# A change to a kernel

A Trainium2 kernel in Tile for eight cores. Each change is traced through the code before it is run; then its result is given, and at the end why.

## The inputs

From the reference program:

~~~python
kernel_name = 'mk_xattn_ffn_d1_seqx_r8_167d5c'
~~~

The reference program's inputs, by name, type and shape, before any split over the cores:

~~~text
x: bfloat16 [32, 128, 128]
ctx_1024: bfloat16 [32, 128, 128]
L0_xattn_Wq: bfloat16 [128, 128]
L0_xattn_bq: bfloat16 [128]
L0_xattn_Wk: bfloat16 [128, 128]
L0_xattn_bk: bfloat16 [128]
L0_xattn_Wv: bfloat16 [128, 128]
L0_xattn_bv: bfloat16 [128]
L0_xattn_Wo: bfloat16 [128, 128]
L0_xattn_bo: bfloat16 [128]
L0_ffn_w_g: bfloat16 [8, 128]
L0_ffn_c_fc: bfloat16 [8, 128, 512]
L0_ffn_c_proj: bfloat16 [8, 512, 128]
~~~

## The kernel

This version passes the check below. Lines that stand in the diff are not repeated here, as marked.

~~~python
import concourse.bass as bass
import concourse.tile as tile
from concourse import mybir
from concourse.masks import make_identity, make_upper_triangular
F32 = mybir.dt.float32
I32 = mybir.dt.int32
BF = mybir.dt.bfloat16
H = mybir.dt.float16
ALU = mybir.AluOpType
ACTF = mybir.ActivationFunctionType
AX = mybir.AxisListType
ET = mybir.EngineType
NB = 4
E = 8
CAP = 1280.0
GROUPS = [list(range(8))]
RSQ8 = 8.0 ** -0.5
DEN_MAX = 1e30
def input_shard_spec():
    ax = ("core_a", "core_b", "hbm")
    return {"x": (ax, None, None), "ctx_1024": (ax, None, None)}
def kernel(tc, ins, outs):
    nc = tc.nc
    V, S, G, T = nc.vector, nc.scalar, nc.gpsimd, nc.tensor
    out = outs[0][:]
# ... lines 26 to 31 stand in the diff
        ps = es.enter_context(tc.tile_pool(name="ps", bufs=1, space=bass.MemoryType.PSUM))
# ... lines 33 to 39 stand in the diff
        cr = ins["ctx_1024"].rearrange("b p c -> p b c")
        nc.sync.dma_start(out=x[:, 0:2, :], in_=xr[:, 0:2, :])
        nc.scalar.dma_start(out=ctx[:, 0:2, :], in_=cr[:, 0:2, :])
        wts = {}
        def ldw(n, eng):
            t = cst.tile([128, 128], BF, name="w" + n)
            eng.dma_start(out=t[:], in_=ins["L0_xattn_" + n])
# ... lines 47 to 60 stand in the diff
        wg = cst.tile([8, 128], BF, name="wg")
        nc.sync.dma_start(out=wg[:], in_=ins["L0_ffn_w_g"])
        wfc = cst.tile([128, E, 512], BF, name="wfc")
# ... lines 64 to 139 stand in the diff
        x1h = cst.tile([128, NB, 128], H, name="x1h")
# ... lines 141 to 179 stand in the diff
                s = big()
                for j in (2 * jp, 2 * jp + 1):
                    r = slice(32 * j, 32 * j + 32)
                    T.matmul(out=s[:, (j % 2) * 512:(j % 2) * 512 + 512], lhsT=QT[r, b, :],
                             rhs=Km[r, b, :, :].rearrange("p m k -> p (m k)"), start=True, stop=True)
                V.tensor_reduce(out=NM[:, 2 * jp:2 * jp + 2, 0:4], in_=s[:].rearrange("p (j m k) -> p j m k", j=2, m=4),
                                axis=AX.X, op=ALU.max, negate=True)
            mt = sm(H, 1024)
            T.transpose(out=mt[:, 0:128], in_=NM[:].rearrange("p j m -> p (j m)"), identity=ident[:])
            mT = wk.tile([128, 128], H, name="mT")
            V.tensor_copy(out=mT[:], in_=mt[:, 0:128])
            for jp in range(2):
                s = big()
                for m in range(4):
                    for j in (2 * jp, 2 * jp + 1):
                        r = slice(32 * j, 32 * j + 32)
                        o = s[:, (j % 2) * 512 + m * 128:(j % 2) * 512 + m * 128 + 128]
                        T.matmul(out=o, lhsT=Km[r, b, m, :], rhs=QT[r, b, :], start=True, stop=False)
# ... lines 198 to 225 stand in the diff
                T.matmul(out=pl[:, i * 8:i * 8 + 8], lhsT=tv[:, i, :], rhs=wgT[:], start=True, stop=True)
# ... lines 227 to 250 stand in the diff
                    o = pr[:, (2 * hb + i) * 16:(2 * hb + i) * 16 + 16]
# ... lines 252 to 257 stand in the diff
            S.activation(out=ex[:], in_=d[:], func=ACTF.Exp)
            p = wk.tile([128, NB, 2], F32, name="pp")
# ... lines 260 to 267 stand in the diff
            off = wk.tile([128, 16], F32, name="off")
            V.tensor_reduce(out=off[:], in_=pm[:], axis=AX.X, op=ALU.add)
# ... lines 270 to 342 stand in the diff
            for bb in range(2):
                G.affine_select(out=perm[:, i, bb, :], in_=perm[:, i, bb, :], pattern=[[-2, 128]],
                                compare_op=ALU.not_equal, fill=1.0, base=128 * bb - i, channel_multiplier=1)
        ltc = cst.tile([128, 8, 8], F32, name="ltc")
        G.memset(ltc[:], 1.0)
        G.affine_select(out=ltc[:], in_=ltc[:], pattern=[[1, 8], [-1, 8]], compare_op=ALU.is_gt, fill=0.0, base=0,
                        channel_multiplier=0)
# ... lines 350 to 378 stand in the diff
~~~

## The check

Each version is built for the chip and then run in the instruction-level simulator with its race detector on. The run must end, and the outputs must be finite and agree with the reference within bounds. A version can fail by a data race, a semaphore race, a deadlock, NaN or inf, wrong values, a read of memory that it has not written, or a refusal by the build. The simulator fills memory that was never written with NaN and refuses most reads of bytes that still belong to an earlier tile. Tile gives a tile its slot at its first write; tiles of one tag take their slots in the order in which the code first writes them, while other ready work may be reordered; a deadlock over slots is found when the kernel is built. The race detector takes semaphore waits and drains, with what follows from them, as order. Queue order serves between TensorE's matmuls and transposes, except in the row-tile case below; on another engine it does not order a compute instruction's write after an earlier compute instruction's read, whatever the distance. It also counts as data races, when nothing orders them, two engines on one PSUM bank and 32-partition quadrant, reads included; two matmuls from different row tiles of one tiling mode into one bank and quadrant; and two Pool instructions in which different Q7 cores both read or both write the same 16 partitions, the cores being counted from each operand's start partition. A wait on an engine's compute instruction covers its earlier compute instructions. Most reads of SBUF or PSUM bytes last written under another tensor's name are refused, padding included.

## Change 1, to the kernel above

~~~diff
--- before.py
+++ after.py
@@ -26,6 +26,7 @@
     ins = {k: v[:] for k, v in ins.items()}
     from contextlib import ExitStack
     with ExitStack() as es:
+        es.enter_context(tc.manual_schedule(engines={ET.PE, ET.Activation, ET.DVE, ET.Pool}))
         cst = es.enter_context(tc.tile_pool(name="cst", bufs=1))
         wk = es.enter_context(tc.tile_pool(name="wk", bufs=2))
         ffp = es.enter_context(tc.tile_pool(name="ffp", bufs=3))
@@ -33,7 +34,11 @@
         def big():
             return ps.tile([128, 1024], F32, tag="big", bufs=2, name="big")
         def sm(dt=F32, cols=512):
-            return ps.tile([128, cols], dt, tag="sm", bufs=3, name="sm")
+            return ps.tile([128, cols], dt, tag="sm", bufs=1, name="sm")
+        def yd_(dt=F32, cols=512):
+            return ps.tile([128, cols], dt, tag="yd", bufs=2, name="yd")
+        def acc_(dt=F32, cols=512):
+            return ps.tile([128, cols], dt, tag="acc", bufs=1, name="acc")
         x = cst.tile([128, NB, 128], BF, name="x")
         ctx = cst.tile([128, NB, 128], BF, name="ctx")
         xr = ins["x"].rearrange("b p c -> p b c")
@@ -47,14 +52,16 @@
             wts[n] = t
         ldw("Wk", nc.scalar)
         ldw("Wq", nc.sync)
-        nc.sync.dma_start(out=x[:, 2:4, :], in_=xr[:, 2:4, :])
-        nc.scalar.dma_start(out=ctx[:, 2:4, :], in_=cr[:, 2:4, :])
         bia = {}
-        for n in ("bk", "bq", "bv"):
+        def ldb(n):
             t = cst.tile([128, 1], BF, name="b" + n)
             nc.sync.dma_start(out=t[:], in_=ins["L0_xattn_" + n].rearrange("(p o) -> p o", o=1))
             bia[n] = t
+        ldb("bq")
+        nc.sync.dma_start(out=x[:, 2:4, :], in_=xr[:, 2:4, :])
+        nc.sync.dma_start(out=ctx[:, 2:4, :], in_=cr[:, 2:4, :])
         ldw("Wv", nc.sync)
+        ldb("bv")
         ldw("Wo", nc.sync)
         bo = cst.tile([128, 128], BF, name="bo")
         nc.sync.dma_start(out=bo[:], in_=ins["L0_xattn_bo"].partition_broadcast(128))
@@ -64,76 +71,82 @@
         wpj = cst.tile([128, E, 4, 128], BF, name="wpj")
         for e0 in (0, 4):
             nc.sync.dma_start(out=wfc[:, e0:e0 + 4, :], in_=ins["L0_ffn_c_fc"][e0:e0 + 4].rearrange("e c f -> c e f"))
-        for e0 in (0, 4):
             nc.sync.dma_start(
                 out=wpj[:, e0:e0 + 4, :, :],
                 in_=ins["L0_ffn_c_proj"][e0:e0 + 4].rearrange("e (p j) c -> p e j c", j=4),
             )
         identb = cst.tile([128, 128], BF, name="identb")
         make_identity(nc, identb[:])
+        mh = cst.tile([128, NB], F32, name="mh")
+        G.memset(mh[:], -0.5)
+        cmask = cst.tile([128, 4, 4, 4, 8], BF, name="cmask")
+        V.memset(cmask[:], 0.0)
+        for m in range(4):
+            V.memset(cmask[:, m, :, m, :], 1.0)
         ident = cst.tile([128, 128], H, name="ident")
         V.tensor_copy(out=ident[:], in_=identb[:])
-        mh = cst.tile([128, NB], F32, name="mh")
-        G.memset(mh[:], -0.5)
-        R = cst.tile([128, 32], F32, name="R")
-        V.tensor_reduce(out=R[:], in_=identb[:].rearrange("p (j m) -> p m j", j=4), axis=AX.X, op=ALU.add)
-        msk = cst.tile([128, 4], F32, name="msk")
-        V.tensor_reduce(out=msk[:], in_=R[:].rearrange("p (m d) -> p m d", m=4), axis=AX.X, op=ALU.add)
-        mskb = cst.tile([128, 4], BF, name="mskb")
-        V.tensor_copy(out=mskb[:], in_=msk[:])
-        vaug = cst.tile([128, NB, 16, 9], BF, name="vaug")
-        G.memset(vaug[:], 1.0)
-        def layernorm(src, nb, dst, tagp):
-            mv = wk.tile([128, nb, 2], F32, name=tagp + "mv")
-            for i in range(nb):
-                st = wk.tile([128, 6], F32, name=tagp + "st", tag=tagp + "st", bufs=2)
+        def flat(ap):
+            return ap.rearrange("p b t -> p (b t)")
+        def ln_stats(src, tag):
+            mv = cst.tile([128, 2, 2], F32, name=tag + "mv")
+            sts = []
+            for i in range(2):
+                st = cst.tile([128, 6], F32, name=f"{tag}st{i}")
                 V.bn_stats(out=st[:], in_=src[:, i, :])
-                V.bn_aggr(out=mv[:, i, :], in_=st[:])
-            rs = wk.tile([128, nb], F32, name=tagp + "rs")
+                sts.append(st)
+            for i in range(2):
+                V.bn_aggr(out=mv[:, i, :], in_=sts[i][:])
+            rs = cst.tile([128, 2], F32, name=tag + "rs")
             V.tensor_scalar_add(out=rs[:], in0=mv[:, :, 1], scalar1=1e-5)
-            G.tensor_tensor(out=rs[:], in0=rs[:], in1=mh[:, 0:nb], op=ALU.pow)
-            for i in range(nb):
+            G.tensor_tensor(out=rs[:], in0=rs[:], in1=mh[:, 0:2], op=ALU.pow)
+            return mv, rs
+        def ln_apply(src, dst, mv, rs):
+            for i in range(2):
                 V.tensor_scalar(out=dst[:, i, :], in0=src[:, i, :], scalar1=mv[:, i, 0:1], scalar2=rs[:, i:i + 1],
                                 op0=ALU.subtract, op1=ALU.mult)
-        def transposes(src, nb, dt):
-            pt = sm(dt, 1024)
-            for i in range(nb):
+        def transposes(pt, src, dt):
+            for i in range(2):
                 T.transpose(out=pt[:, i * 128:(i + 1) * 128], in_=src[:, i, :], identity=(identb if dt == BF else ident)[:])
-            return pt
         ctxT = cst.tile([128, NB, 128], BF, name="ctxT")
         xn = cst.tile([128, NB, 128], H, name="xn")
         xnT = cst.tile([128, NB, 128], H, name="xnT")
         Km = cst.tile([128, NB, 4, 128], H, name="Km")
         QT = cst.tile([128, NB, 128], H, name="QT")
-        bks = cst.tile([128, 4], F32, name="bks")
-        V.tensor_scalar(out=bks[:], in0=msk[:], scalar1=bia["bk"][:], scalar2=None, op0=ALU.mult)
-        def flat(ap):
-            return ap.rearrange("p b t -> p (b t)")
-        def qkv(hb):
-            bs = slice(2 * hb, 2 * hb + 2)
-            layernorm(x[:, bs, :], 2, xn[:, bs, :], "l1")
-            pt = transposes(ctx[:, bs, :], 2, BF)
-            S.activation(out=flat(ctxT[:, bs, :]), in_=pt[:, 0:256], func=ACTF.Copy)
-            pk = sm()
-            T.matmul(out=pk[:, 0:256], lhsT=wts["Wk"][:], rhs=flat(ctxT[:, bs, :]), start=True, stop=True)
-            pt2 = transposes(xn[:, bs, :], 2, H)
-            pkv = pk[:, 0:256].rearrange("p (b k) -> p b k", b=2)
+        Wkm = cst.tile([128, 4, 128], BF, name="Wkm")
+        vaug = cst.tile([128, NB, 16, 9], BF, name="vaug")
+        h0, h1 = slice(0, 2), slice(2, 4)
+        def kproj(b, copy):
+            pk = yd_()
             for m in range(4):
-                if m % 2 == 0:
-                    V.tensor_scalar(out=Km[:, bs, m, :], in0=pkv, scalar1=bia["bk"][:], scalar2=mskb[:, m:m + 1],
-                                    op0=ALU.add, op1=ALU.mult)
-                else:
-                    S.activation(out=Km[:, bs, m, :], in_=pkv, func=ACTF.Identity, bias=bks[:, m:m + 1],
-                                 scale=msk[:, m:m + 1])
-            V.tensor_copy(out=flat(xnT[:, bs, :]), in_=pt2[:, 0:256])
-            pq = sm()
+                T.matmul(out=pk[:, m * 128:(m + 1) * 128], lhsT=Wkm[:, m, :], rhs=ctxT[:, b, :], start=True, stop=True)
+            if copy == "act":
+                S.activation(out=Km[:, b].rearrange("p m k -> p (m k)"), in_=pk[:], func=ACTF.Copy)
+            else:
+                V.tensor_copy(out=Km[:, b].rearrange("p m k -> p (m k)"), in_=pk[:])
+        def qproj(bs):
+            pq = acc_()
             T.matmul(out=pq[:, 0:256], lhsT=wts["Wq"][:], rhs=flat(xnT[:, bs, :]), start=True, stop=True)
-            V.tensor_scalar(out=flat(QT[:, bs, :]), in0=pq[:, 0:256], scalar1=bia["bq"][:], scalar2=None, op0=ALU.add)
+            return pq
+        def vproj(bs):
             pv = sm()
             for i in range(2):
-                T.matmul(out=pv[:, i * 128:(i + 1) * 128], lhsT=ctxT[:, 2 * hb + i, :], rhs=wts["Wv"][:],
-                         start=True, stop=True)
+                T.matmul(out=pv[:, i * 128:(i + 1) * 128], lhsT=ctxT[:, bs.start + i, :], rhs=wts["Wv"][:], start=True, stop=True)
             V.tensor_copy(out=vaug[:, bs, :, 0:8], in_=pv[:, 0:256].rearrange("p (b h d) -> p b h d", b=2, h=16))
+        st0 = ln_stats(x[:, h0, :], "l10")
+        pt = sm(BF, 1024)
+        transposes(pt, ctx[:, h0, :], BF)
+        S.activation(out=flat(ctxT[:, h0, :]), in_=pt[:, 0:256], func=ACTF.Copy)
+        V.tensor_tensor(out=Wkm[:], in0=wts["Wk"][:].unsqueeze(1).to_broadcast([128, 4, 128]),
+                        in1=cmask[:].rearrange("p m j n d -> p m (j n d)"), op=ALU.mult)
+        kproj(0, "act")
+        kproj(1, "act")
+        ln_apply(x[:, h0, :], xn[:, h0, :], *st0)
+        ptx = sm(H, 1024)
+        transposes(ptx, xn[:, h0, :], H)
+        V.tensor_copy(out=flat(xnT[:, h0, :]), in_=ptx[:, 0:256])
+        pq = qproj(h0)
+        V.tensor_scalar(out=flat(QT[:, h0, :]), in0=pq[:, 0:256], scalar1=bia["bq"][:], scalar2=None, op0=ALU.add)
+        G.memset(vaug[:], 1.0)
         x1 = cst.tile([128, NB, 128], F32, name="x1")
         xn2 = cst.tile([128, NB, 128], H, name="xn2")
         xn2T = cst.tile([128, NB, 128], H, name="xn2T")
@@ -141,39 +154,44 @@
         lg = cst.tile([128, NB, E], F32, name="lg")
         t8 = cst.tile([128, NB, E], F32, name="t8")
         dn = cst.tile([128, NB, 16], F32, name="dn")
-        def finish_attention(b, Et, flagged):
-            av = sm()
-            avv = av[:, 0:144].rearrange("p (h d) -> p h d", h=16)
+        Ets = {}
+        def scores(b, jp):
+            if jp == 0:
+                Ets[b] = wk.tile([128, 16, 128], BF, name="Et")
+            s = big()
+            for m in range(4):
+                for j in (2 * jp, 2 * jp + 1):
+                    r = slice(32 * j, 32 * j + 32)
+                    T.matmul(out=s[:, (j % 2) * 512 + m * 128:(j % 2) * 512 + m * 128 + 128], lhsT=Km[r, b, m, :],
+                             rhs=QT[r, b, :], start=True, stop=True)
+            S.activation(out=Ets[b][:, 8 * jp:8 * jp + 8, :], in_=s[:].rearrange("p (h q) -> p h q", h=8),
+                         func=ACTF.Exp, scale=RSQ8)
+        cns, cTs = {}, {}
+        def av(b, flagged=True):
+            a = yd_()
+            avv = a[:, 0:144].rearrange("p (h d) -> p h d", h=16)
             for h in range(16):
-                T.matmul(out=avv[:, h, :], lhsT=Et[:, h, :], rhs=vaug[:, b, h, :], start=True, stop=True)
+                T.matmul(out=avv[:, h, :], lhsT=Ets[b][:, h, :], rhs=vaug[:, b, h, :], start=True, stop=True)
             ri = wk.tile([128, 16], F32, name="ri")
             V.reciprocal(out=ri[:], in_=avv[:, :, 8])
+            cn = wk.tile([128, 128], H, name="cn")
+            cns[b] = cn
+            V.tensor_tensor(out=cn[:].rearrange("p (h d) -> p h d", h=16), in0=avv[:, :, 0:8],
+                            in1=ri[:].unsqueeze(2).to_broadcast([128, 16, 8]), op=ALU.mult)
             if flagged:
                 V.tensor_tensor(out=dn[:, b, :], in0=avv[:, :, 8], in1=ri[:], op=ALU.max)
-            cn = wk.tile([128, 128], H, name="cn")
-            V.tensor_tensor(out=cn[:].rearrange("p (h d) -> p h d", h=16), in0=avv[:, :, 0:8],
-                            in1=ri[:].unsqueeze(2).to_broadcast([128, 16, 8]), op=ALU.mult)
+        def ctr(b):
             ct = sm(H, 1024)
-            T.transpose(out=ct[:, 0:128], in_=cn[:], identity=ident[:])
+            T.transpose(out=ct[:, 0:128], in_=cns[b][:], identity=ident[:])
             cT = wk.tile([128, 128], H, name="cT")
+            cTs[b] = cT
             V.tensor_scalar(out=cT[:], in0=ct[:, 0:128], scalar1=bia["bv"][:], scalar2=None, op0=ALU.add)
+        def wo_(b):
             po = sm()
-            T.matmul(out=po[:, 0:128], lhsT=cT[:], rhs=wts["Wo"][:], start=True, stop=True)
+            T.matmul(out=po[:, 0:128], lhsT=cTs[b][:], rhs=wts["Wo"][:], start=True, stop=True)
             V.tensor_tensor(out=x1[:, b, :], in0=po[:, 0:128], in1=xb[:, b, :], op=ALU.add)
-        def fast_scores(b):
-            Et = wk.tile([128, 16, 128], BF, name="Et")
-            for jp in range(2):
-                s = big()
-                for m in range(4):
-                    for j in (2 * jp, 2 * jp + 1):
-                        r = slice(32 * j, 32 * j + 32)
-                        T.matmul(out=s[:, (j % 2) * 512 + m * 128:(j % 2) * 512 + m * 128 + 128], lhsT=Km[r, b, m, :],
-                                 rhs=QT[r, b, :], start=True, stop=True)
-                S.activation(out=Et[:, 8 * jp:8 * jp + 8, :], in_=s[:].rearrange("p (h q) -> p h q", h=8),
-                             func=ACTF.Exp, scale=RSQ8)
-            return Et
         def slow_attention(b):
-            Et = wk.tile([128, 16, 128], BF, name="Et")
+            Ets[b] = Et = wk.tile([128, 16, 128], BF, name="Et")
             NM = wk.tile([128, 4, 32], H, name="NM")
             V.memset(NM[:], 0.0)
             for jp in range(2):
@@ -198,28 +216,38 @@
                         T.matmul(out=o, lhsT=sel[r, m, :], rhs=mT[r, :], start=False, stop=True)
                 S.activation(out=Et[:, 8 * jp:8 * jp + 8, :], in_=s[:].rearrange("p (h q) -> p h q", h=8),
                              func=ACTF.Exp, scale=RSQ8)
-            finish_attention(b, Et, False)
-        def fallback(bs):
-            b0, n = bs[0], len(bs)
+            av(b, False)
+            ctr(b)
+            wo_(b)
+        flags = {}
+        def flag(hb):
             mx = wk.tile([128, 1], F32, name="mx")
-            V.tensor_reduce(out=mx[:], in_=dn[:, b0:b0 + n, :], axis=AX.XY, op=ALU.max)
+            V.tensor_reduce(out=mx[:], in_=dn[:, 2 * hb:2 * hb + 2, :], axis=AX.XY, op=ALU.max)
             fl = wk.tile([128, 1], H, name="fl")
             V.tensor_scalar(out=fl[:], in0=mx[:], scalar1=DEN_MAX, scalar2=None, op0=ALU.is_gt)
-            pf = sm()
+            pf = acc_()
             T.matmul(out=pf[:, 0:1], lhsT=ones[:], rhs=fl[:], start=True, stop=True)
             fi = wk.tile([128, 1], I32, name="fi")
+            flags[hb] = fi
             V.tensor_copy(out=fi[:], in_=pf[:, 0:1])
-            val = nc.values_load(fi[0:1, 0:1], engines=(ET.PE, ET.DVE, ET.Activation), min_val=0, max_val=128,
+        def fallback(hb):
+            val = nc.values_load(flags[hb][0:1, 0:1], engines=(ET.PE, ET.DVE, ET.Activation), min_val=0, max_val=128,
                                  skip_runtime_bounds_check_because="a count of at most 128 partitions, only compared")
             with tc.If(val > 0):
-                for b in bs:
+                for b in (2 * hb, 2 * hb + 1):
                     slow_attention(b)
-        def mid(hb):
+        def mid_ln(hb):
             bs = slice(2 * hb, 2 * hb + 2)
-            layernorm(x1[:, bs, :], 2, xn2[:, bs, :], "l2")
+            st = ln_stats(x1[:, bs, :], f"l2{hb}")
             G.tensor_copy(out=x1h[:, bs, :], in_=x1[:, bs, :])
-            pt = transposes(xn2[:, bs, :], 2, H)
+            ln_apply(x1[:, bs, :], xn2[:, bs, :], *st)
+        def mid_tr(hb):
+            bs = slice(2 * hb, 2 * hb + 2)
+            pt = sm(H, 1024)
+            transposes(pt, xn2[:, bs, :], H)
             V.tensor_copy(out=flat(xn2T[:, bs, :]), in_=pt[:, 0:256])
+        def mid_lg(hb):
+            bs = slice(2 * hb, 2 * hb + 2)
             pl = sm()
             tv = flat(xn2T[:, bs, :]).rearrange("p (t i) -> p i t", i=2)
             for i in range(2):
@@ -227,24 +255,26 @@
             V.tensor_copy(out=lg[:, bs, :].rearrange("p b e -> p (b e)"), in_=pl[:, 0:16])
             for i in range(2):
                 V.max(out=t8[:, 2 * hb + i, :], in_=lg[:, 2 * hb + i, :])
+            V.tensor_tensor(out=oh[:, bs, 0, :], in0=lg[:, bs, :], in1=t8[:, bs, 0:1].to_broadcast([128, 2, E]), op=ALU.is_equal)
+            ge = wk.tile([128, 2, E], H, name="ge")
+            V.tensor_tensor(out=ge[:], in0=lg[:, bs, :], in1=t8[:, bs, 1:2].to_broadcast([128, 2, E]), op=ALU.is_ge)
+            V.tensor_tensor(out=oh[:, bs, 1, :], in0=ge[:], in1=oh[:, bs, 0, :], op=ALU.subtract)
         oh = cst.tile([128, NB, 2, E], H, name="oh")
         w = cst.tile([128, NB, E], F32, name="w")
-        def route():
-            V.tensor_tensor(out=oh[:, :, 0, :], in0=lg[:], in1=t8[:, :, 0:1].to_broadcast([128, NB, E]), op=ALU.is_equal)
-            ge = wk.tile([128, NB, E], H, name="ge")
-            V.tensor_tensor(out=ge[:], in0=lg[:], in1=t8[:, :, 1:2].to_broadcast([128, NB, E]), op=ALU.is_ge)
-            V.tensor_tensor(out=oh[:, :, 1, :], in0=ge[:], in1=oh[:, :, 0, :], op=ALU.subtract)
-            ohf = [oh[:, t].rearrange("p k e -> p (k e)") for t in range(NB)]
+        ohf = [oh[:, t].rearrange("p k e -> p (k e)") for t in range(NB)]
+        ec = cst.tile([128, 8, 16], F32, name="ec")
+        rt = {}
+        def counts():
             pc = sm()
             for t in range(NB):
                 T.matmul(out=pc[:, 0:16], lhsT=ones[:], rhs=ohf[t], start=(t == 0), stop=(t == NB - 1))
             cnt = cst.tile([128, 16], F32, name="cnt")
             V.tensor_copy(out=cnt[:], in_=pc[:, 0:16])
-            ec = cst.tile([128, 8, 16], F32, name="ec")
             with tc.collective(replica_groups=GROUPS, shared_outs=[ec[:]], sems=1) as cc:
                 (recv,) = cc.sems
                 inc = cc.remote_dma_broadcast_einops(ec[:], cnt[:], remote_sem=recv, repeat="R p f -> S p R f")
                 cc.wait_inc(recv, inc, acquire=[ec[:]])
+        def local_route():
             pr = sm()
             for hb in range(2):
                 for i in range(2):
@@ -252,6 +282,8 @@
                     mats = [(ones, t) for t in range(2 * hb)] + [(ut, 2 * hb), (ut if i else us, 2 * hb + 1)]
                     for n, (l, t) in enumerate(mats):
                         T.matmul(out=o, lhsT=l[:], rhs=ohf[t], start=(n == 0), stop=(n == len(mats) - 1))
+            rk = cst.tile([128, NB, 16], F32, name="rk")
+            V.tensor_copy(out=rk[:].rearrange("p b k -> p (b k)"), in_=pr[:, 0:64])
             d = wk.tile([128, NB], F32, name="dd")
             V.tensor_tensor(out=d[:], in0=t8[:, :, 1], in1=t8[:, :, 0], op=ALU.subtract)
             ex = wk.tile([128, NB], F32, name="ex")
@@ -260,8 +292,11 @@
             V.tensor_scalar(out=d[:], in0=ex[:], scalar1=1.0, scalar2=None, op0=ALU.add)
             V.reciprocal(out=p[:, :, 0], in_=d[:])
             V.tensor_tensor(out=p[:, :, 1], in0=ex[:], in1=p[:, :, 0], op=ALU.mult)
-            wo = wk.tile([128, NB, 2, E], F32, name="wo")
+            wo = cst.tile([128, NB, 2, E], F32, name="wo")
             V.tensor_tensor(out=wo[:], in0=oh[:], in1=p[:].unsqueeze(3).to_broadcast([128, NB, 2, E]), op=ALU.mult)
+            rt.update(rk=rk, wo=wo)
+        def global_route():
+            rk, wo = rt["rk"], rt["wo"]
             pm = wk.tile([128, 16, 8], F32, name="pm")
             V.tensor_tensor(out=pm[:], in0=ec[:].rearrange("p r k -> p k r"), in1=lt[:].unsqueeze(1).to_broadcast([128, 16, 8]),
                             op=ALU.mult)
@@ -270,73 +305,105 @@
             tot = wk.tile([128, 8], F32, name="tot")
             V.tensor_reduce(out=tot[:], in_=ec[:, :, 0:8].rearrange("p r k -> p k r"), axis=AX.X, op=ALU.add)
             V.tensor_tensor(out=off[:, 8:16], in0=off[:, 8:16], in1=tot[:], op=ALU.add)
-            rk = wk.tile([128, NB, 16], F32, name="rk")
-            V.tensor_tensor(out=rk[:], in0=pr[:, 0:64].rearrange("p (b k) -> p b k", b=NB),
-                            in1=off[:].unsqueeze(1).to_broadcast([128, NB, 16]), op=ALU.add)
+            V.tensor_tensor(out=rk[:], in0=rk[:], in1=off[:].unsqueeze(1).to_broadcast([128, NB, 16]), op=ALU.add)
             V.scalar_tensor_tensor(out=rk[:], in0=rk[:], scalar=CAP, in1=wo[:].rearrange("p b k e -> p b (k e)"),
                                    op0=ALU.is_le, op1=ALU.mult)
             V.tensor_tensor(out=w[:], in0=rk[:, :, 0:8], in1=rk[:, :, 8:16], op=ALU.add)
-        A = [[None] * E for _ in range(2)]
+        A, rs_ = {}, {}
         def up(hb, e):
             h = big()
             for j in range(4):
                 T.matmul(out=h[:, j * 256:(j + 1) * 256], lhsT=wfc[:, e, j::4], rhs=flat(xn2T[:, 2 * hb:2 * hb + 2, :]),
                          start=True, stop=True)
             r = ffp.tile([128, 1024], BF, name="r")
+            rs_[hb, e] = r
             S.activation(out=r[:], in_=h[:], func=ACTF.Relu)
+        def sq(hb, e, eng):
             a = cst.tile([128, 4, 256], BF, name=f"A{hb}{e}")
-            A[hb][e] = a
-            eng = G if e % 4 == 3 else V
-            eng.tensor_tensor(out=a[:].rearrange("p j t -> p (j t)"), in0=r[:], in1=r[:], op=ALU.mult)
-        accs = [None, None]
-        yds = {}
+            A[hb, e] = a
+            eng.tensor_tensor(out=a[:].rearrange("p j t -> p (j t)"), in0=rs_[hb, e][:], in1=rs_[hb, e][:], op=ALU.mult)
+        accs, yds, scs = {}, {}, {}
         def down(hb, e):
             if e % 2 == 0:
-                yds[hb] = sm()
-            yd = yds[hb]
+                yds[hb, e // 2] = yd_()
+            yd = yds[hb, e // 2]
             for i in range(2):
                 c0 = ((e % 2) * 2 + i) * 128
                 for j in range(4):
-                    T.matmul(out=yd[:, c0:c0 + 128], lhsT=A[hb][e][:, j, i::2], rhs=wpj[:, e, j, :],
+                    T.matmul(out=yd[:, c0:c0 + 128], lhsT=A[hb, e][:, j, i::2], rhs=wpj[:, e, j, :],
                              start=(j == 0), stop=(j == 3))
-            if e % 2 == 0:
-                return
+        def scale(hb, q):
             bs = slice(2 * hb, 2 * hb + 2)
             sc = ffp.tile([128, 2, 2, 128], BF, name="sc")
-            V.tensor_tensor(out=sc[:], in0=yd[:].rearrange("p (e b c) -> p e b c", e=2, b=2),
-                            in1=w[:, bs, e - 1:e + 1].rearrange("p b e -> p e b").unsqueeze(3).to_broadcast([128, 2, 2, 128]),
+            scs[hb, q] = sc
+            V.tensor_tensor(out=sc[:], in0=yds[hb, q][:].rearrange("p (e b c) -> p e b c", e=2, b=2),
+                            in1=w[:, bs, 2 * q:2 * q + 2].rearrange("p b e -> p e b").unsqueeze(3).to_broadcast([128, 2, 2, 128]),
                             op=ALU.mult)
-            if e == 1:
-                acc = ps.tile([128, 256], F32, tag="acc", bufs=1, name="acc")
-                accs[hb] = acc
-                for i in range(2):
-                    for bb in range(2):
-                        T.matmul(out=acc[:, i * 128:(i + 1) * 128], lhsT=perm[:, i, bb, :], rhs=x1h[:, 2 * hb + bb, :],
-                                 start=(i == 0 and bb == 0), stop=False, skip_group_check=True)
-            for q in range(2):
-                T.matmul(out=accs[hb][:], lhsT=identb[:], rhs=sc[:, q].rearrange("p b c -> p (b c)"),
-                         start=False, stop=(e == E - 1 and q == 1), skip_group_check=True)
+        def acc_init(hb):
+            accs[hb] = acc = acc_()
+            for i in range(2):
+                for bb in range(2):
+                    T.matmul(out=acc[:, i * 128:(i + 1) * 128], lhsT=perm[:, i, bb, :], rhs=x1h[:, 2 * hb + bb, :],
+                             start=(i == 0 and bb == 0), stop=False, skip_group_check=True)
+        def accum(hb, q):
+            for z in range(2):
+                T.matmul(out=accs[hb][:, 0:256], lhsT=identb[:], rhs=scs[hb, q][:, z].rearrange("p b c -> p (b c)"),
+                         start=False, stop=(q == 3 and z == 1), skip_group_check=True)
         every = [cst.tile([128, 8, 256], BF, name=f"every{hb}") for hb in range(2)]
         outv = out.rearrange("b s c -> (b s) c").rearrange("(r h p i) c -> h p r (i c)", r=8, h=2, i=2)
         def emit(hb):
             mine = cst.tile([128, 256], BF, name=f"mine{hb}")
-            S.activation(out=mine[:], in_=accs[hb][:], func=ACTF.Copy)
+            S.activation(out=mine[:], in_=accs[hb][:, 0:256], func=ACTF.Copy)
             with tc.collective(replica_groups=GROUPS, shared_outs=[every[hb][:]], sems=1) as cc:
                 (recv,) = cc.sems
                 inc = cc.remote_dma_broadcast_einops(every[hb][:], mine[:], remote_sem=recv, repeat="R p f -> S p R f")
                 cc.wait_inc(recv, inc, acquire=[every[hb][:]])
             nc.sync.dma_start(out=outv[hb], in_=every[hb][:])
-        qkv(0)
+        scores(0, 0)
+        scores(0, 1)
+        st1 = ln_stats(x[:, h1, :], "l11")
+        vproj(h0)
+        pt = sm(BF, 1024)
+        transposes(pt, ctx[:, h1, :], BF)
+        V.tensor_copy(out=flat(ctxT[:, h1, :]), in_=pt[:, 0:256])
+        ln_apply(x[:, h1, :], xn[:, h1, :], *st1)
+        xb = cst.tile([128, NB, 128], F32, name="xb")
+        G.tensor_tensor(out=xb[:], in0=x[:], in1=bo[:].unsqueeze(1).to_broadcast([128, NB, 128]), op=ALU.add)
+        ones = cst.tile([128, 128], H, name="ones")
+        G.memset(ones[:], 1.0)
+        scores(1, 0)
+        kproj(2, "dve")
+        ptx = sm(H, 1024)
+        transposes(ptx, xn[:, h1, :], H)
+        V.tensor_copy(out=flat(xnT[:, h1, :]), in_=ptx[:, 0:256])
+        scores(1, 1)
+        pq = qproj(h1)
+        V.tensor_scalar(out=flat(QT[:, h1, :]), in0=pq[:, 0:256], scalar1=bia["bq"][:], scalar2=None, op0=ALU.add)
+        av(0)
+        scores(2, 0)
+        ctr(0)
+        kproj(3, "dve")
+        vproj(h1)
+        scores(2, 1)
+        wo_(0)
+        av(1)
+        scores(3, 0)
+        ctr(1)
+        pw = acc_(BF, 1024)
+        T.transpose(out=pw[:, 0:8], in_=wg[:], identity=identb[0:8, 0:8])
+        wgT = cst.tile([128, 8], H, name="wgT")
+        V.tensor_copy(out=wgT[:], in_=pw[:, 0:8])
+        R = cst.tile([128, 32], F32, name="R")
+        V.tensor_reduce(out=R[:], in_=identb[:].rearrange("p (j m) -> p m j", j=4), axis=AX.X, op=ALU.add)
+        flag(0)
+        scores(3, 1)
+        wo_(1)
         ut = cst.tile([128, 128], H, name="ut")
         make_upper_triangular(nc, ut[:], val=1.0, diag=True)
         us = cst.tile([128, 128], H, name="us")
         make_upper_triangular(nc, us[:], val=1.0, diag=False)
-        ones = cst.tile([128, 128], H, name="ones")
-        G.memset(ones[:], 1.0)
         sel = cst.tile([128, 4, 128], H, name="sel")
         G.tensor_copy(out=sel[:], in_=R[:, 0:4].unsqueeze(2).to_broadcast([128, 4, 128]))
-        xb = cst.tile([128, NB, 128], F32, name="xb")
-        G.tensor_tensor(out=xb[:], in0=x[:], in1=bo[:].unsqueeze(1).to_broadcast([128, NB, 128]), op=ALU.add)
         perm = cst.tile([128, 2, 2, 128], H, name="perm")
         G.memset(perm[:], 0.0)
         for i in range(2):
@@ -350,29 +417,89 @@
         pid = nc.gpsimd.partition_id()
         lt = cst.tile([128, 8], F32, name="lt")
         G.tensor_copy(out=lt[:], in_=ltc[:, bass.ds(pid, 1), :].rearrange("p o r -> p (o r)"))
-        e0 = fast_scores(0)
-        qkv(1)
-        pw = sm(BF, 1024)
-        T.transpose(out=pw[:, 0:8], in_=wg[:], identity=identb[0:8, 0:8])
-        wgT = cst.tile([128, 8], H, name="wgT")
-        V.tensor_copy(out=wgT[:], in_=pw[:, 0:8])
-        e1 = fast_scores(1)
-        finish_attention(0, e0, True)
-        e2 = fast_scores(2)
-        finish_attention(1, e1, True)
-        e3 = fast_scores(3)
-        finish_attention(2, e2, True)
-        finish_attention(3, e3, True)
-        fallback([0, 1, 2, 3])
-        mid(0)
-        mid(1)
-        route()
-        for e in range(E):
-            up(0, e)
-        for e in range(E):
-            down(0, e)
-            up(1, e)
+        av(2)
+        fallback(0)
+        mid_ln(0)
+        ctr(2)
+        av(3)
+        mid_tr(0)
+        up(0, 0)
+        wo_(2)
+        up(0, 1)
+        ctr(3)
+        mid_lg(0)
+        flag(1)
+        wo_(3)
+        sq(0, 0, V)
+        up(0, 2)
+        sq(0, 1, G)
+        down(0, 0)
+        fallback(1)
+        mid_ln(1)
+        up(0, 3)
+        sq(0, 2, V)
+        down(0, 1)
+        mid_tr(1)
+        mid_lg(1)
+        counts()
+        sq(0, 3, V)
+        up(0, 4)
+        down(0, 2)
+        sq(0, 4, G)
+        local_route()
+        up(0, 5)
+        down(0, 3)
+        acc_init(0)
+        sq(0, 5, V)
+        up(0, 6)
+        sq(0, 6, V)
+        up(0, 7)
+        sq(0, 7, V)
+        up(1, 0)
+        sq(1, 0, G)
+        global_route()
+        scale(0, 0)
+        accum(0, 0)
+        scale(0, 1)
+        down(0, 4)
+        down(0, 5)
+        accum(0, 1)
+        up(1, 1)
+        scale(0, 2)
+        sq(1, 1, V)
+        down(0, 6)
+        down(0, 7)
+        accum(0, 2)
+        up(1, 2)
+        scale(0, 3)
+        sq(1, 2, V)
+        down(1, 0)
+        accum(0, 3)
+        down(1, 1)
+        up(1, 3)
         emit(0)
-        for e in range(E):
-            down(1, e)
+        sq(1, 3, V)
+        acc_init(1)
+        scale(1, 0)
+        up(1, 4)
+        accum(1, 0)
+        sq(1, 4, G)
+        down(1, 2)
+        down(1, 3)
+        scale(1, 1)
+        up(1, 5)
+        sq(1, 5, V)
+        accum(1, 1)
+        up(1, 6)
+        sq(1, 6, V)
+        down(1, 4)
+        down(1, 5)
+        scale(1, 2)
+        up(1, 7)
+        sq(1, 7, V)
+        accum(1, 2)
+        down(1, 6)
+        down(1, 7)
+        scale(1, 3)
+        accum(1, 3)
         emit(1)
~~~

### Trace

1. Hunks in order.
- Hunk 1 adds `tc.manual_schedule` for PE, Activation, DVE and Pool.
- Hunk 2 sets tag `sm` to `bufs=1`, adds `yd` (bufs 2) and `acc` (bufs 1).
- Hunk 3 drops the load of `bk` and reorders DMAs.
- Hunk 4 adds `cmask`, `Wkm`, `kproj`, `qproj`, `vproj`, `ln_stats`, `ln_apply`; removes `msk`, `mskb`, `bks`.
- Hunk 5 splits attention into `scores`, `av`, `ctr`, `wo_`.
- Hunk 6 splits `flag` from `fallback` (now one `tc.If` per half) and splits `mid`.
- Hunks 7 to 9 move the `oh` writes into `mid_lg`, split `route`, and move `rk` and `wo` to `cst`.
- Hunks 10 and 11 split `up`/`sq` and `down`/`scale`/`accum` and give a new call order.

2. PSUM space. `big` is [128,1024] fp32, 4 KiB, two banks, times 2 = 4 banks. `sm` 1, `yd` 2, `acc` 1. `sm(H,1024)` and `acc_(BF,1024)` are 2048 bytes, one bank. Total 8 of 8, as before (4+3+1). It fits exactly.

3. Does masking `Wk` equal the old masking of the output? Old: `R[p,m]=1` where p%32==m, `msk[p,m]=1` where (p%32)//8==m. New: `cmask[:, m, j, n, d]` is 1 where n==m, column c = 32j+8n+d. `lhsT=Wkm[:, m, :]` makes column c the output partition, so partition c is kept when (c%32)//8==m. Same mask. The four `kproj` matmuls are single `start=True, stop=True` writes into disjoint 128-column blocks of one bank, full row tile; the Trainium skill, PSUM page, states that a first matmul clears bits and leaves data, so earlier blocks survive.

4. Dropped `bk`. With the bias the score is q·k + q·bk, and q·bk is the same for all keys of one query and head. It cancels between numerator and the ones column of `vaug`. Only the overflow range moves, and `flag` tests `dn` against `DEN_MAX` on both the denominator and its reciprocal. The values hold mathematically.

5. First writers. `vaug`: `G.memset(vaug[:], 1.0)` precedes `vproj(h0)`, which precedes `av(0)`; `vproj(h1)` precedes `av(2)`. `Km[:,2]` by `kproj(2)` before `scores(2,0)`, after `ctxT[:, h1]` is copied; `kproj(3)` before `scores(3,0)`. `QT[:, h1]` before `scores(2,0)`. `xb` before `wo_(0)`, `ones` before `flag(0)`, `R` before `sel`, `sel` before `fallback(0)`, `wgT` before `mid_lg(0)`, `ut`/`us` before `local_route`, `w` by `global_route` before `scale(0,0)`. `flag(0)` needs `dn[:,0:2]`: `av(0)`, `av(1)` done; `flag(1)` follows `av(3)`. `oh` is defined before `mid_lg` is called. No early read.

6. Tag `sm`, one slot. Each user is read in the same function or the next line: `ctr` by `cT`, `wo_` by `x1`, `counts` by `cnt`. `pr` was read late in the old `route`; now `V.tensor_copy(out=rk..., in_=pr[:, 0:64])` frees it before `global_route`. In `slow_attention`, `mt` is copied into `mT` at once. One slot suffices.

7. Tag `acc`, one slot: `pq`(h0), `pq`(h1), `pw`, `pf`(0), `pf`(1), `accs[0]`, `accs[1]`. Each is read before the next is written; `emit(0)` copies `accs[0]` before `acc_init(1)`. Accumulation: only the first `perm` matmul has `start`, columns 128:256 find clear bits and overwrite, as in the passing code, and no other tile shares that bank while the group is open.

8. Tag `yd`, two slots. `kproj` and `av` tiles are read at once. `down(0,0)` opens (0,0), live until `scale(0,0)`; `down(0,2)` opens (0,1). `down(0,4)` comes after `scale(0,0)` and `scale(0,1)`; `down(0,6)` after `scale(0,2)`; `down(1,0)` after `scale(0,3)`; `down(1,2)` after `scale(1,0)`; `down(1,4)`, `down(1,6)` likewise. Outside the `If`, at most two live. Inside `fallback(1)`, (0,0) holds one slot and the two slow `av` tiles use the other in turn, each released by its own DVE reads. Tight but satisfiable when a free slot can be reused. (0,0) is half written across the `If` and read only after `down(0,1)`.

9. Tag `r`, three slots: `up(0,0)`, `up(0,1)`, `sq(0,0)`, `up(0,2)`, `sq(0,1)`, `up(0,3)`, `sq(0,2)`, `sq(0,3)`; never more than two live. `sc`: each `scale` is followed by its `accum`; `scale(0,1)` to `accum(0,1)` spans only `down` calls.

10. Tag `Et`, `wk` with two slots. `scores(2,0)` follows `av(0)`, `scores(3,0)` follows `av(1)`, `av(2)` precedes `fallback(0)`. At `fallback(0)`, Et of batch 3 is written and unread: `av(3)` comes after. Inside the `If`, two slow `Et` tiles share the one free slot in turn; the first is released by `av(0, False)` before the second is written. Tag `cn` is the same: `cns[2]` is live until `ctr(2)` after the block, and the slow `cn` tiles take the other slot in turn. At `fallback(1)` no `Et`, `cn` or `cT` tile is live: `ctr(3)` and `wo_(3)` are done.

11. Does the dictionary overwrite misdirect a read? `slow_attention` sets `Ets[b]`, `cns[b]`, `cTs[b]` for b in 0,1 at `fallback(0)`, and for 2,3 at `fallback(1)`. `wo_(1)` precedes the first and `wo_(3)` the second, so `ctr(2)` and `av(3)` still read the fast tiles. `mid_ln(hb)` follows `fallback(hb)`, so `x1` is final.

12. Fixed queue order against the collective. `counts()` follows `mid_lg(1)`. Only `global_route` reads `ec`. On DVE, `sq(0,3)`, `sq(0,5)`, `sq(0,6)` and `sq(0,7)` precede it. `sq(0,4,G)` and `sq(1,0,G)` need Relu outputs that do not depend on `ec`. PE's first wait on `w` is `accum(0,0)`, behind `scale(0,0)`, whose inputs `down(0,0..1)` are earlier on PE. Every call depends only on earlier calls, so program order holds no cycle. The engine that carries the wait is not printed.

13. Races. `scores` keeps j=2jp and 2jp+1 in separate banks via `(j % 2) * 512`; jp=1 writes a new `big` tile, and a reused slot waits on the Exp read. `kproj` now reads `pk` from one engine only. `av` reads `avv` only on DVE, one PSUM input per instruction. Pool: `rs` is written by DVE before the `pow`; `sq` on Pool reads `r` in SBUF from partition 0, same cores on every operand. The `cmask` memsets and the in-place `rk` update are same-engine dependencies that Tile tracks.

14. Operands. `cmask[:, m, :, m, :]` is a 3-D bf16 pattern in SBUF. `Wkm` reads a broadcast input from partition 0. `Km[:, b]` is 512 contiguous fp16 values. SBUF growth is a few KiB per partition.

15. Weighing. No printed line gives an unwritten read, wrong value or unordered access. The remaining risks are builder matters: slot handling when `Et`, `cn` and `yd` tiles stay live across `tc.If` (deadlock), and `manual_schedule` with collectives; the Trainium skill does not say. The riskiest access is the slow `av` in `fallback(1)` with `yds[0,0]` live, closed by `bufs=2` on `yd` and `down(0, 2)` coming only after the block. The forecast is a pass, with deadlock the likeliest alternative.

Verdict before the run: it passes the check (chance of passing: 62 in 100).

### Result

The version deadlocked.

~~~text
concourse.bass_interp.DeadlockException: Deadlock detected!
Tile Et_471 (needed by I-470, BassTileConditionalBlock from kernel.py::236) is waiting for a slot of tag 'Et' (without tag= or offset=, a tile's tag is its name) of pool 'wk' (bufs=2); only 1 of that tag's slots is held (by Et_368), but this control-flow block can't start until as many are free as its body uses.
If the tiles on a line above must be live at the same time, raise bufs= for their tag or give some of them another tag.
Core 0, ins I-631, InstBNStats from kernel.py::95 deadlocked waiting for instruction I-549, InstTensorTensor from kernel.py::192 to complete in instruction I-631
Core 0, ins I-631, InstBNStats from kernel.py::95 deadlocked waiting for instruction I-470, BassTileConditionalBlock from kernel.py::236 to start in instruction I-631
Core 0, ins I-633, InstBNStats from kernel.py::95 deadlocked waiting for instruction I-628, InstTensorTensor from kernel.py::192 to complete in instruction I-633
Core 0, ins I-633, InstBNStats from kernel.py::95 deadlocked waiting for instruction I-631, InstBNStats from kernel.py::95 to start in instruction I-633
Core 0, ins I-634, InstBNStatsAggregate from kernel.py::98 deadlocked waiting for instruction I-631, InstBNStats from kernel.py::95 to complete in instruction I-634
Core 0, ins I-634, InstBNStatsAggregate from kernel.py::98 deadlocked waiting for instruction I-633, InstBNStats from kernel.py::95 to start in instruction I-634
Core 0, ins I-635, InstBNStatsAggregate from kernel.py::98 deadlocked waiting for instruction I-634, InstBNStatsAggregate from kernel.py::98 to start in instruction I-635
Core 0, ins I-637, InstTensorScalarPtr from kernel.py::100 deadlocked waiting for instruction I-635, InstBNStatsAggregate from kernel.py::98 to complete in instruction I-637
Core 0, ins I-637, InstTensorScalarPtr from kernel.py::100 deadlocked
~~~

## Why change 1 failed

Another version passed the same check. Against the failing version (the hunks that bear on the fault; 2 others are left out):

~~~diff
--- before.py
+++ after.py
@@ -191,34 +190,43 @@
             T.matmul(out=po[:, 0:128], lhsT=cTs[b][:], rhs=wts["Wo"][:], start=True, stop=True)
             V.tensor_tensor(out=x1[:, b, :], in0=po[:, 0:128], in1=xb[:, b, :], op=ALU.add)
         def slow_attention(b):
-            Ets[b] = Et = wk.tile([128, 16, 128], BF, name="Et")
-            NM = wk.tile([128, 4, 32], H, name="NM")
+            Et = wk.tile([128, 16, 128], BF, name="EtS", bufs=1)
+            NM = wk.tile([128, 4, 32], H, name="NM", bufs=1)
             V.memset(NM[:], 0.0)
-            for jp in range(2):
-                s = big()
-                for j in (2 * jp, 2 * jp + 1):
-                    r = slice(32 * j, 32 * j + 32)
-                    T.matmul(out=s[:, (j % 2) * 512:(j % 2) * 512 + 512], lhsT=QT[r, b, :],
-                             rhs=Km[r, b, :, :].rearrange("p m k -> p (m k)"), start=True, stop=True)
-                V.tensor_reduce(out=NM[:, 2 * jp:2 * jp + 2, 0:4], in_=s[:].rearrange("p (j m k) -> p j m k", j=2, m=4),
-                                axis=AX.X, op=ALU.max, negate=True)
-            mt = sm(H, 1024)
+            for j in range(4):
+                s = acc_()
+                r = slice(32 * j, 32 * j + 32)
+                T.matmul(out=s[:], lhsT=QT[r, b, :], rhs=Km[r, b, :, :].rearrange("p m k -> p (m k)"), start=True, stop=True)
+                V.tensor_reduce(out=NM[:, j, 0:4], in_=s[:].rearrange("p (m k) -> p m k", m=4), axis=AX.X, op=ALU.max,
+                                negate=True)
+            mt = acc_(H, 1024)
             T.transpose(out=mt[:, 0:128], in_=NM[:].rearrange("p j m -> p (j m)"), identity=ident[:])
-            mT = wk.tile([128, 128], H, name="mT")
+            mT = wk.tile([128, 128], H, name="mT", bufs=1)
             V.tensor_copy(out=mT[:], in_=mt[:, 0:128])
-            for jp in range(2):
-                s = big()
+            for j in range(4):
+                s = acc_()
+                r = slice(32 * j, 32 * j + 32)
                 for m in range(4):
-                    for j in (2 * jp, 2 * jp + 1):
-                        r = slice(32 * j, 32 * j + 32)
-                        o = s[:, (j % 2) * 512 + m * 128:(j % 2) * 512 + m * 128 + 128]
-                        T.matmul(out=o, lhsT=Km[r, b, m, :], rhs=QT[r, b, :], start=True, stop=False)
-                        T.matmul(out=o, lhsT=sel[r, m, :], rhs=mT[r, :], start=False, stop=True)
-                S.activation(out=Et[:, 8 * jp:8 * jp + 8, :], in_=s[:].rearrange("p (h q) -> p h q", h=8),
-                             func=ACTF.Exp, scale=RSQ8)
-            av(b, False)
-            ctr(b)
-            wo_(b)
+                    o = s[:, m * 128:m * 128 + 128]
+                    T.matmul(out=o, lhsT=Km[r, b, m, :], rhs=QT[r, b, :], start=True, stop=False)
+                    T.matmul(out=o, lhsT=sel[r, m, :], rhs=mT[r, :], start=False, stop=True)
+                S.activation(out=Et[:, 4 * j:4 * j + 4, :], in_=s[:].rearrange("p (h q) -> p h q", h=4), func=ACTF.Exp, scale=RSQ8)
+            a = acc_()
+            avv = a[:, 0:144].rearrange("p (h d) -> p h d", h=16)
+            for h in range(16):
+                T.matmul(out=avv[:, h, :], lhsT=Et[:, h, :], rhs=vaug[:, b, h, :], start=True, stop=True)
+            ri = wk.tile([128, 16], F32, name="riS", bufs=1)
+            V.reciprocal(out=ri[:], in_=avv[:, :, 8])
+            cn = wk.tile([128, 128], H, name="cnS", bufs=1)
+            V.tensor_tensor(out=cn[:].rearrange("p (h d) -> p h d", h=16), in0=avv[:, :, 0:8],
+                            in1=ri[:].unsqueeze(2).to_broadcast([128, 16, 8]), op=ALU.mult)
+            ct = acc_(H, 1024)
+            T.transpose(out=ct[:, 0:128], in_=cn[:], identity=ident[:])
+            cT = wk.tile([128, 128], H, name="cTS", bufs=1)
+            V.tensor_scalar(out=cT[:], in0=ct[:, 0:128], scalar1=bia["bv"][:], scalar2=None, op0=ALU.add)
+            po = acc_()
+            T.matmul(out=po[:, 0:128], lhsT=cT[:], rhs=wts["Wo"][:], start=True, stop=True)
+            V.tensor_tensor(out=x1[:, b, :], in0=po[:, 0:128], in1=xb[:, b, :], op=ALU.add)
         flags = {}
         def flag(hb):
             mx = wk.tile([128, 1], F32, name="mx")
~~~

The rule comes from the message: a `tc.If` block starts only when as many slots of a tag are free as its body uses.

`wk` has `bufs=2`. The body of `fallback(0)` runs `Ets[b] = Et = wk.tile([128, 16, 128], BF, name="Et")` for b = 0 and 1, so it needs both slots. Et_368 holds one. It is likely `Ets[3]`, written by `scores(3, 0)` and read only by `av(3)`, which is called after `fallback(0)`; `tc.manual_schedule` likely keeps `av(3)` behind the block. One slot is free and two are needed, so I-470 never starts. The `bn_stats` I-631, likely from `mid_ln(0)`, waits on the block, and the other printed lines follow from it.

The passing kernel allocated the same tag in `slow_attention`, but `fallback([0, 1, 2, 3])` came after `finish_attention(3, e3, True)`, when no `Et` tile had a reader left.

The repair cures it. `name="EtS", bufs=1` gives the block its own tag, as do `riS`, `cnS` and `cTS`. All its PSUM tiles come from `acc_()`, whose slot is free once `pf` is copied to `fi`. This also removes the same pattern on `cn` at `fallback(0)` and `yd` at `fallback(1)`; that these would deadlock is likely, not run.

On a chip. The build stops while the instructions are being ordered, so no program exists and nothing reaches a chip.

The trace in hindsight. Step 10 stood on the fault. It noted that batch 3's `Et` is "written and unread" at `fallback(0)`, then closed with "two slow `Et` tiles share the one free slot in turn". That assumed the block could start with one of the tag's two slots free, which nothing printed supports. A slot can pass from tile to tile inside a block, as the repair's two `EtS` tiles under `bufs=1` show, but here the body used both `Et` slots and both had to be free at entry. The count was available: `bufs=2`, one tile live until `av(3)`, two allocations from `for b in (2 * hb, 2 * hb + 1)`, and a base version that entered the block with no `Et` reader left.

The same assumption closed `cn` in step 10 and `yd` in steps 8 and 15 ("closed by `bufs=2` on `yd`"); under the message's rule those closures likely fail too, not run. Step 12's "program order holds no cycle" counted data dependencies only, not slot waits. Step 15 listed this deadlock as an open risk, with `Et` named, and still forecast a pass.

To carry over. When a change moves a `tc.If` earlier or lets tiles stay live across it, count for each tag used in the body the slots held by tiles whose last reader comes after the block. If the free slots are fewer than the body uses for tiles first written in it, and the schedule keeps those last readers behind the block, as `tc.manual_schedule` likely does here, forecast a deadlock instead of assuming reuse in turn.
